# First raw-Bass version of a gated cross-attention block plus top-2 MoE feed-forward, with hand-placed semaphores and rolled loops on all five engines

A Trainium2 kernel in raw Bass, reviewed for correctness before it was run.

## The reference

~~~python
import numpy as np
import jax
import jax.numpy as jnp
def _softmax(x, axis=-1):
    return jax.nn.softmax(x, axis=axis)
def _gelu(x):
    return jax.nn.gelu(x, approximate=True)
def _silu(x):
    return jax.nn.silu(x)
def _sigmoid(x):
    return jax.nn.sigmoid(x)
def _layernorm(x, axis=-1, eps=1e-05):
    m = jnp.mean(x, axis=axis, keepdims=True)
    v = jnp.var(x, axis=axis, keepdims=True)
    return (x - m) / jnp.sqrt(v + eps)
def _scatter_add(tgt, idx, src, axis=0):
    return tgt.at[idx].add(src)
def _segment_sum(src, seg, n):
    return jax.ops.segment_sum(src, seg, n)
kernel_name = 'mk_flamingo_gated_d1_seqx_r8_f60df6'
def setup_inputs(seed: int=0):
    np.random.seed(seed)
    _w = jnp.asarray
    def _rec_inputs():
        import jax
        import jax.numpy as jnp
        _rk = jax.random.key(seed)
        x = -0.0003929 + 0.9999 * jax.random.normal(jax.random.fold_in(_rk, 1), (16, 100, 128), jnp.float32)
        _lenS = 100 - jax.random.randint(jax.random.fold_in(_rk, 7), (16,), 0, max(1, 100 // 4) + 1, jnp.int32)
        _lenS2 = 1444 - jax.random.randint(jax.random.fold_in(_rk, 8), (16,), 0, max(1, 1444 // 4) + 1, jnp.int32)
        _ctx_1024P = jax.random.normal(jax.random.fold_in(_rk, 11), (16, 16, 128), jnp.float32)
        _ctx_1024c = jax.random.dirichlet(jax.random.fold_in(_rk, 511), 0.3 * jnp.ones((16,), jnp.float32), (16, 1444))
        _ctx_1024t = jnp.einsum('bsk,bkd->bsd', _ctx_1024c, _ctx_1024P)
        _ctx_1024t = _ctx_1024t * jax.lax.rsqrt(jnp.mean(jnp.square(_ctx_1024t)) + 1e-12) * 0.953939
        ctx_1024 = 2.81802e-05 + 1.00001 * (_ctx_1024t + 0.3 * jax.random.normal(jax.random.fold_in(_rk, 611), (16, 1444, 128), jnp.float32))
        _validS = jnp.arange(100)[None, :] < _lenS[:, None]
        _validS2 = jnp.arange(1444)[None, :] < _lenS2[:, None]
        _causal = jnp.tril(jnp.ones((100, 100), dtype=bool))
        mask_BxS2_fk0 = jnp.where(jnp.broadcast_to(_validS2[:, :], (16, 1444)), 0.0, 1.0).astype(jnp.float32)
        _g = jax.random.normal(jax.random.fold_in(_rk, 9001), (2, 1), jnp.float32)
        _g = jnp.sign(_g) * jnp.maximum(jnp.abs(_g), 1.0) + (_g == 0) * 1.0
        g_xattn = _g[0]
        g_ffn = _g[1]
        return (x, ctx_1024, mask_BxS2_fk0, g_xattn, g_ffn)
    x, ctx_1024, mask_BxS2_fk0, g_xattn, g_ffn = _rec_inputs()
    def _L0_xattn_setup():
        import jax, jax.numpy as jnp
        import numpy as np
        B, LQ, LK, D = (8, 256, 256, 128)
        key = jax.random.key(seed)
        k1, k2, k3, k4, k5 = jax.random.split(key, 5)
        inp = jax.random.normal(k1, (B, LQ, D), dtype=jnp.float32)
        memory = jax.random.normal(k2, (B, LK, D), dtype=jnp.float32)
        mask = (jax.random.uniform(k3, (B, LK)) < 0.15).astype(jnp.float32)
        w_input = jax.random.uniform(k4, (1, D), dtype=jnp.float32, minval=-1.0 / np.sqrt(D), maxval=1.0 / np.sqrt(D))
        dot_scale = jax.random.uniform(k5, (D,), dtype=jnp.float32, minval=0.0, maxval=1.0 / np.sqrt(D))
        return {'input': inp, 'memory': memory, 'mask': mask, 'w_input': w_input, 'dot_scale': dot_scale}
    _L0_xattn_all = _L0_xattn_setup()
    _L0_xattn_in = {k: v for k, v in _L0_xattn_all.items() if k in ('w_input', 'dot_scale')}
    del _L0_xattn_all
    def _L0_ffn_setup():
        import jax, jax.numpy as jnp
        import numpy as np
        B, S, D, F, E, TOPK = (4, 256, 128, 512, 8, 2)
        def _moe_forward(x, W_router, W_gate, W_up, W_down):
            logits = jnp.einsum('bsd,ed->bse', x, W_router)
            probs = jax.nn.softmax(logits, axis=-1)
            gates, indices = jax.lax.top_k(probs, TOPK)
            gates = gates / jnp.sum(gates, axis=-1, keepdims=True)
            weights = jnp.sum(gates[..., None] * jax.nn.one_hot(indices, E, dtype=x.dtype), axis=-2)
            weights_e = jnp.moveaxis(weights, -1, 0)
            def body(acc, params):
                wg, wu, wd, wt = params
                gate = jax.nn.silu(jnp.einsum('bsd,fd->bsf', x, wg))
                up = jnp.einsum('bsd,fd->bsf', x, wu)
                y = jnp.einsum('bsf,df->bsd', gate * up, wd)
                return (acc + wt[..., None] * y, None)
            out, _ = jax.lax.scan(body, jnp.zeros_like(x), (W_gate, W_up, W_down, weights_e))
            return out
        key = jax.random.key(seed)
        k1, k2, k3, k4, k5 = jax.random.split(key, 5)
        x = jax.random.normal(k1, (B, S, D), dtype=jnp.float32)
        W_router = jax.random.normal(k2, (E, D), dtype=jnp.float32) / np.sqrt(D)
        W_gate = jax.random.normal(k3, (E, F, D), dtype=jnp.float32) / np.sqrt(D)
        W_up = jax.random.normal(k4, (E, F, D), dtype=jnp.float32) / np.sqrt(D)
        W_down = jax.random.normal(k5, (E, D, F), dtype=jnp.float32) / np.sqrt(F)
        return {'x': x, 'W_router': W_router, 'W_gate': W_gate, 'W_up': W_up, 'W_down': W_down}
    _L0_ffn_all = _L0_ffn_setup()
    _L0_ffn_in = {k: v for k, v in _L0_ffn_all.items() if k in ('W_router', 'W_gate', 'W_up', 'W_down')}
    del _L0_ffn_all
    return {'x': x, 'ctx_1024': ctx_1024, 'mask_BxS2_fk0': mask_BxS2_fk0, 'g_xattn': g_xattn, 'g_ffn': g_ffn, 'L0_xattn_w_input': _L0_xattn_in['w_input'], 'L0_xattn_dot_scale': _L0_xattn_in['dot_scale'], 'L0_ffn_W_router': _L0_ffn_in['W_router'], 'L0_ffn_W_gate': _L0_ffn_in['W_gate'], 'L0_ffn_W_up': _L0_ffn_in['W_up'], 'L0_ffn_W_down': _L0_ffn_in['W_down']}
def reference(x, ctx_1024, mask_BxS2_fk0, g_xattn, g_ffn, L0_xattn_w_input, L0_xattn_dot_scale, L0_ffn_W_router, L0_ffn_W_gate, L0_ffn_W_up, L0_ffn_W_down):
    import jax
    import jax.numpy as jnp
    def _L0_xattn_ref(input, memory, mask, w_input, dot_scale):
        import jax, jax.numpy as jnp
        import numpy as np
        B, LQ, LK, D = (8, 256, 256, 128)
        input_dot = jnp.einsum('bqd,od->bqo', input, w_input)
        cross_dot = jnp.einsum('bqd,bkd->bqk', input * dot_scale, memory)
        att = input_dot + cross_dot - 1e+30 * mask[:, None, :]
        weight_one = jax.nn.softmax(att, axis=-1)
        output_one = jnp.einsum('bqk,bkd->bqd', weight_one, memory)
        return output_one
    def _L0_ffn_ref(x, W_router, W_gate, W_up, W_down):
        import jax, jax.numpy as jnp
        import numpy as np
        B, S, D, F, E, TOPK = (4, 256, 128, 512, 8, 2)
        def _moe_forward(x, W_router, W_gate, W_up, W_down):
            logits = jnp.einsum('bsd,ed->bse', x, W_router)
            probs = jax.nn.softmax(logits, axis=-1)
            gates, indices = jax.lax.top_k(probs, TOPK)
            gates = gates / jnp.sum(gates, axis=-1, keepdims=True)
            weights = jnp.sum(gates[..., None] * jax.nn.one_hot(indices, E, dtype=x.dtype), axis=-2)
            weights_e = jnp.moveaxis(weights, -1, 0)
            def body(acc, params):
                wg, wu, wd, wt = params
                gate = jax.nn.silu(jnp.einsum('bsd,fd->bsf', x, wg))
                up = jnp.einsum('bsd,fd->bsf', x, wu)
                y = jnp.einsum('bsf,df->bsd', gate * up, wd)
                return (acc + wt[..., None] * y, None)
            out, _ = jax.lax.scan(body, jnp.zeros_like(x), (W_gate, W_up, W_down, weights_e))
            return out
        return _moe_forward(x, W_router, W_gate, W_up, W_down)
    x = x + jnp.tanh(g_xattn[0]) * _L0_xattn_ref(_layernorm(x, axis=-1), ctx_1024, mask_BxS2_fk0, L0_xattn_w_input, L0_xattn_dot_scale)
    x = x + jnp.tanh(g_ffn[0]) * _L0_ffn_ref(_layernorm(x, axis=-1), L0_ffn_W_router, L0_ffn_W_gate, L0_ffn_W_up, L0_ffn_W_down)
    return x
_drawn_inputs = setup_inputs
def setup_inputs(seed=0):
    import zlib
    import numpy as np
    out = dict(_drawn_inputs(seed))
    spreads = {}
    factors = {}
    for name, (base, spread) in spreads.items():
        noise = np.random.default_rng([zlib.crc32(name.encode()), seed]).standard_normal(out[name].shape)
        drawn = base * np.exp(spread * noise) if base else spread * noise
        out[name] = jnp.asarray(drawn.astype(out[name].dtype))
    for name, factor in factors.items():
        out[name] = (out[name] * factor).astype(out[name].dtype)
    return out
~~~

## The kernel

A first version; none has passed the check yet.

The kernel fuses layer norm, masked cross-attention over 1444 keys, a tanh-gated residual, a second layer norm, top-2 routing over eight experts and the gated MoE output. Attention is software-pipelined over batches with a four-slot context ring, ping-pong PSUM banks for the transposes, and evacuation split between ScalarE and VectorE. The input dot product is folded into the keys as `ctx*dot_scale + w_input`. The feed-forward phase keeps all expert weights resident and streams gate/up matmuls, SiLU, weighting, transpose and down-projection per expert.

~~~python
from contextlib import ExitStack
import concourse.bass as bass
from concourse import mybir
ALU = mybir.AluOpType
ACT = mybir.ActivationFunctionType
F32 = mybir.dt.float32
I32 = mybir.dt.int32
X = mybir.AxisListType.X
P = 128
CHUNKS = 12
GROUPS = 3
GROUP = CHUNKS // GROUPS
RING = 4
NEG = -1e30
LOWEST = -3.0e38
EPS = 1e-5
def key_order(keys):
    full, extra = divmod(keys, CHUNKS)
    rows = [full + (c < extra) for c in range(CHUNKS)]
    starts = [sum(rows[:c]) for c in range(CHUNKS)]
    return rows, starts
def build(nc, x, ctx, mask, g_xattn, g_ffn, w_input, dot_scale, w_router, w_gate, w_up, w_down, out):
    B, Q, D = x.shape
    K = ctx.shape[1]
    E = w_router.shape[1]
    F = w_gate.shape[2]
    FC = F // P
    rows, starts = key_order(K)
    full = K // CHUNKS
    extra = K - full * CHUNKS
    group_start = [starts[g * GROUP] for g in range(GROUPS)] + [K]
    assert D == P and Q + GROUP * Q <= 512 and B % RING == 0
    mask_scaled = nc.dram_tensor("mask_scaled", [B, K], F32).ap()
    with ExitStack() as stack:
        def sb(name, shape, dt=F32):
            return stack.enter_context(nc.sbuf_tensor(name, shape, dt))
        def sem(name):
            return stack.enter_context(nc.semaphore(name))
        psum = stack.enter_context(nc.psum_tensor("psum", [P, 8, 512], F32))
        scores_ps = psum[:, 0:3, :].rearrange("p a n -> p (a n)")
        ctxT_ps = [psum[:, 3, :], psum[:, 4, :]]
        probsT_ps = [psum[:, 5, :], psum[:, 6, :]]
        attn_ps = psum[:, 7, 0:D]
        identity = sb("identity", [P, P])
        identity_pad = sb("identity_pad", [1, 1])
        x_all = sb("x_all", [Q, B, D])
        x2_all = sb("x2_all", [Q, B, D])
        mask_rows = sb("mask_rows", [B, K])
        mask_neg = sb("mask_neg", [B, K])
        maskb = sb("maskb", [Q, 2, K])
        wi_col = sb("wi_col", [P, 1])
        ds_col = sb("ds_col", [P, 1])
        gates_in = sb("gates_in", [P, 2])
        tanh_g = sb("tanh_g", [P, 2])
        wr_sb = sb("wr_sb", [P, E])
        wg_sb = sb("wg_sb", [P, E, F])
        wu_sb = sb("wu_sb", [P, E, F])
        wd_sb = sb("wd_sb", [P, E, FC, D])
        ctx_sb = [sb(f"ctx_sb{s}", [full + 1, CHUNKS, D]) for s in range(RING)]
        ctxT = sb("ctxT", [P, K])
        stats1 = sb("stats1", [Q, 6])
        mv1 = sb("mv1", [Q, 2])
        rstd1 = sb("rstd1", [Q, 1])
        var1 = sb("var1", [Q, 1])
        var2 = sb("var2", [Q, 1])
        power = sb("power", [Q, 1])
        xn = sb("xn", [Q, 2, D])
        qT = sb("qT", [P, 2, Q])
        scores = sb("scores", [Q, 2, K])
        probs = sb("probs", [Q, 2, K])
        probsT = sb("probsT", [P, CHUNKS, Q])
        rowmax = sb("rowmax", [Q, 2])
        negmax = sb("negmax", [Q, 2])
        rowsum = sb("rowsum", [Q, 2])
        recip = sb("recip", [Q, 2])
        gain = sb("gain", [Q, 2])
        stats2 = sb("stats2", [Q, 6])
        mv2 = sb("mv2", [Q, 2])
        rstd2 = sb("rstd2", [Q, 1])
        xn2 = sb("xn2", [Q, 2, D])
        xT2 = sb("xT2", [P, 2, Q])
        logits = sb("logits", [Q, B, E])
        expert_i = sb("expert_i", [Q, B, E], I32)
        expert_m8 = sb("expert_m8", [Q, B, E])
        eq = sb("eq", [Q, B, E])
        first = sb("first", [Q, B, E])
        second = sb("second", [Q, B, E])
        rest = sb("rest", [Q, B, E])
        weights = sb("weights", [Q, B, E])
        m1 = sb("m1", [Q, B])
        m2 = sb("m2", [Q, B])
        idx = sb("idx", [Q, B])
        t2 = sb("t2", [Q, B])
        t1 = sb("t1", [Q, B])
        den = sb("den", [Q, B])
        gate1 = sb("gate1", [Q, B])
        gate2 = sb("gate2", [Q, B])
        xT_all = sb("xT_all", [P, B, Q])
        xT_e = sb("xT_e", [P, 2, Q])
        sil = sb("sil", [Q, 2, F])
        hid = sb("hid", [Q, 2, F])
        hidT = sb("hidT", [P, 2, FC, Q])
        out_sb = sb("out_sb", [Q, 2, D])
        x_loaded = sem("x_loaded")
        small_loaded = sem("small_loaded")
        mask_raw = sem("mask_raw")
        mask_scaled_done = sem("mask_scaled_done")
        mask_stored = sem("mask_stored")
        mask_loaded = [sem(f"mask_loaded{s}") for s in range(2)]
        ctx_loaded = [sem(f"ctx_loaded{s}") for s in range(RING)]
        weights_loaded = sem("weights_loaded")
        identity_zeroed = sem("identity_zeroed")
        identity_done = sem("identity_done")
        var1_done = sem("var1_done")
        var2_done = sem("var2_done")
        power_set = sem("power_set")
        setup_done = sem("setup_done")
        tanh_done = sem("tanh_done")
        stats1_done = sem("stats1_done")
        mv1_done = sem("mv1_done")
        rstd1_done = sem("rstd1_done")
        xn_done = sem("xn_done")
        qT_raw = sem("qT_raw")
        qT_done = sem("qT_done")
        ctxT_raw = sem("ctxT_raw")
        ctxT_act = sem("ctxT_act")
        ctxT_dve = sem("ctxT_dve")
        scores_raw = sem("scores_raw")
        scores_done = sem("scores_done")
        negmax_done = sem("negmax_done")
        probs_done = sem("probs_done")
        probsT_raw = sem("probsT_raw")
        probsT_done = sem("probsT_done")
        attn_raw = sem("attn_raw")
        recip_done = sem("recip_done")
        gain_done = sem("gain_done")
        x2_done = sem("x2_done")
        stats2_done = sem("stats2_done")
        mv2_done = sem("mv2_done")
        rstd2_done = sem("rstd2_done")
        xn2_done = sem("xn2_done")
        xT2_raw = sem("xT2_raw")
        xT2_done = sem("xT2_done")
        logits_raw = sem("logits_raw")
        logits_done = sem("logits_done")
        iota_done = sem("iota_done")
        route_step = sem("route_step")
        t2_done = sem("t2_done")
        xTe_done = sem("xTe_done")
        gu_done = sem("gu_done")
        sil_done = sem("sil_done")
        hid_done = sem("hid_done")
        hidT_raw = sem("hidT_raw")
        hidT_done = sem("hidT_done")
        y_done = sem("y_done")
        out_done = sem("out_done")
        out_stored = sem("out_stored")
        def wait(eng, semaphore, value):
            if not isinstance(value, int) or value > 0:
                eng.wait_ge(semaphore, value)
        def over_batches(eng, step):
            step(0, 0)
            step(0, 1)
            with eng.Fori(0, (B - RING) // RING) as i:
                for k in range(2, RING + 2):
                    step(i, k)
            for k in range(B - RING + 2, B):
                step(0, k)
        def apart(eng):
            eng.wait_ge(setup_done, 1)
        block = stack.enter_context(nc.Block())
        @block.sync
        def _(sp):
            def load_ctx(b, slot):
                sp.dma_start(ctx_sb[slot][0:full, :, :],
                             ctx[b, 0:full * CHUNKS, :].rearrange("(p c) d -> p c d", c=CHUNKS)).then_inc(ctx_loaded[slot], 16)
                sp.dma_start(ctx_sb[slot][full:full + 1, 0:extra, :],
                             ctx[b, full * CHUNKS:K, :].rearrange("(p c) d -> p c d", p=1)).then_inc(ctx_loaded[slot], 16)
            def load_mask(b, slot):
                sp.dma_start(maskb[:, slot, :], mask_scaled[b, :].partition_broadcast(Q)).then_inc(mask_loaded[slot], 16)
            sp.dma_start(mask_rows[:, :], mask).then_inc(mask_raw, 16)
            sp.dma_start(x_all[:, 0:1, :], x[0:1, :, :].rearrange("b q d -> q b d")).then_inc(x_loaded, 16)
            load_ctx(0, 0)
            sp.dma_start(x_all[:, 1:B, :], x[1:B, :, :].rearrange("b q d -> q b d")).then_inc(x_loaded, 16)
            load_ctx(1, 1)
            sp.wait_ge(mask_scaled_done, 1)
            sp.dma_start(mask_scaled, mask_neg[:, :]).then_inc(mask_stored, 16)
            sp.wait_ge(mask_stored, 16)
            load_mask(0, 0)
            load_mask(1, 1)
            load_ctx(2, 2)
            load_ctx(3, 3)
            with sp.Fori(0, (B - RING) // RING) as i:
                for k in range(RING):
                    sp.wait_ge(scores_done, i * RING + k + 1)
                    load_mask(i * RING + (k + 2), k % 2)
                    sp.wait_ge(attn_raw, i * RING + k + 1)
                    load_ctx(i * RING + (k + RING), k)
            for k in range(B - RING, B - 2):
                sp.wait_ge(scores_done, k + 1)
                load_mask(k + 2, k % 2)
            for b in range(B):
                sp.wait_ge(out_done, b + 1)
                sp.dma_start(out[b, :, :], out_sb[:, b % 2, :]).then_inc(out_stored, 16)
            sp.wait_ge(out_stored, 16 * B)
        @block.gpsimd
        def _(pool):
            nc.gpsimd.memset(identity[:, :], 0.0).then_inc(identity_zeroed, 1)
            pool.wait_ge(identity_zeroed, 1)
            nc.gpsimd.affine_select(out=identity[:, :], in_=identity[:, :], compare_op=ALU.not_equal, fill=1.0,
                                    base=0, pattern=[[-1, P]], channel_multiplier=1).then_inc(identity_done, 1)
            nc.gpsimd.iota(expert_i[:, :, :], pattern=[[0, B], [1, E]], base=-E, channel_multiplier=0).then_inc(iota_done, 1)
            nc.gpsimd.memset(power[:, :], -0.5).then_inc(power_set, 1)
            pool.wait_ge(power_set, 1)
            nc.gpsimd.memset(identity_pad[:, :], 0.0).then_inc(setup_done, 1)
            for mv, var, rstd, mv_done, var_done, rstd_done in ((mv1, var1, rstd1, mv1_done, var1_done, rstd1_done),
                                                                (mv2, var2, rstd2, mv2_done, var2_done, rstd2_done)):
                with pool.Fori(0, B) as b:
                    pool.wait_ge(mv_done, b + 1)
                    apart(pool)
                    nc.gpsimd.tensor_scalar(var[:, :], mv[:, 1:2], EPS, None, ALU.add).then_inc(var_done, 1)
                    pool.wait_ge(var_done, b + 1)
                    nc.gpsimd.tensor_tensor(rstd[:, :], var[:, :], power[:, :], ALU.pow).then_inc(rstd_done, 1)
        @block.scalar
        def _(act):
            act.dma_start(wi_col[:, :], w_input.rearrange("o d -> d o")).then_inc(small_loaded, 16)
            act.dma_start(ds_col[:, :], dot_scale.rearrange("(d o) -> d o", o=1)).then_inc(small_loaded, 16)
            act.dma_start(gates_in[:, 0:1], g_xattn.partition_broadcast(P)).then_inc(small_loaded, 16)
            act.dma_start(gates_in[:, 1:2], g_ffn.partition_broadcast(P)).then_inc(small_loaded, 16)
            act.dma_start(wr_sb[:, :], w_router).then_inc(weights_loaded, 16)
            act.dma_start(wg_sb[:, :, :], w_gate).then_inc(weights_loaded, 16)
            act.dma_start(wu_sb[:, :, :], w_up).then_inc(weights_loaded, 16)
            act.dma_start(wd_sb[:, :, :, :], w_down).then_inc(weights_loaded, 16)
            act.wait_ge(small_loaded, 64)
            nc.scalar.activation(tanh_g[:, :], gates_in[:, :], ACT.Tanh).then_inc(tanh_done, 1)
            def evacuate_ctxT(i, k):
                b = i * RING + k
                act.wait_ge(ctxT_raw, b * GROUPS + 1)
                wait(act, scores_raw, b)
                nc.scalar.activation(ctxT[:, 0:group_start[1]], ctxT_ps[(k * GROUPS) % 2][:, 0:group_start[1]],
                                     ACT.Identity, bias=wi_col[:, 0:1], scale=ds_col[:, 0:1]).then_inc(ctxT_act, 1)
            def evacuate_qT(i, k):
                b = i * RING + k
                act.wait_ge(qT_raw, b + 1)
                nc.scalar.activation(qT[:, k % 2, :], probsT_ps[((k - 2) * GROUPS) % 2][:, GROUP * Q:GROUP * Q + Q],
                                     ACT.Copy).then_inc(qT_done, 1)
            def evacuate_probsT(i, k, g):
                b = i * RING + k
                act.wait_ge(probsT_raw, b * GROUPS + g + 1)
                wait(act, attn_raw, b)
                n = rows[g * GROUP]
                nc.scalar.activation(probsT[0:n, g * GROUP:(g + 1) * GROUP, :],
                                     probsT_ps[(k * GROUPS + g) % 2][0:n, 0:GROUP * Q].rearrange("p (c q) -> p c q", c=GROUP),
                                     ACT.Copy).then_inc(probsT_done, 1)
            def step(i, k):
                b = i * RING + k
                if k > 0:
                    for g in range(GROUPS):
                        evacuate_probsT(i, k - 1, g)
                        if g == 0 and k + 1 < B:
                            evacuate_qT(i, k + 1)
                elif k + 1 < B:
                    evacuate_qT(i, k + 1)
                if k + 1 < B:
                    evacuate_ctxT(i, k + 1)
                act.wait_ge(negmax_done, b + 1)
                wait(act, probsT_raw, (b - 1) * GROUPS)
                nc.scalar.activation(probs[:, k % 2, :], scores[:, k % 2, :], ACT.Exp, bias=negmax[:, k % 2:k % 2 + 1],
                                     accum_out=rowsum[:, k % 2:k % 2 + 1]).then_inc(probs_done, 1)
            evacuate_qT(0, 0)
            evacuate_ctxT(0, 0)
            over_batches(act, step)
            for g in range(GROUPS):
                evacuate_probsT(0, B - 1, g)
            with act.Fori(0, B // 2) as i:
                for k in range(2):
                    b = i * 2 + k
                    act.wait_ge(xT2_raw, b + 1)
                    nc.scalar.activation(xT2[:, k, :], ctxT_ps[k][:, 0:Q], ACT.Copy).then_inc(xT2_done, 1)
            act.wait_ge(route_step, 10)
            nc.scalar.activation(t2[:, :], t1[:, :], ACT.Exp).then_inc(t2_done, 1)
            with act.Fori(0, B) as i:
                for e in range(E + 1):
                    n = i * E + e
                    if e < E:
                        act.wait_ge(gu_done, n + 1)
                        act.wait_ge(hid_done, n)
                        nc.scalar.activation(sil[:, e % 2, :], psum[0:Q, e % 2, :], ACT.Silu).then_inc(sil_done, 1)
                    if e > 0:
                        act.wait_ge(hidT_raw, n)
                        nc.scalar.activation(hidT[:, (e - 1) % 2, :, :], psum[:, 4 + (e - 1) % 2, 0:FC * Q].rearrange(
                            "p (c q) -> p c q", c=FC), ACT.Copy).then_inc(hidT_done, 1)
        @block.vector
        def _(dve):
            dve.wait_ge(mask_raw, 16)
            nc.vector.tensor_scalar(mask_neg[:, :], mask_rows[:, :], NEG, None, ALU.mult).then_inc(mask_scaled_done, 1)
            dve.wait_ge(small_loaded, 64)
            dve.wait_ge(tanh_done, 1)
            def layer_norm(i, k):
                b = i * RING + k
                dve.wait_ge(x_loaded, 16 if isinstance(i, int) and k == 0 else 32)
                wait(dve, mv1_done, b)
                nc.vector.bn_stats(stats1[:, :], x_all[:, b, :]).then_inc(stats1_done, 1)
                dve.wait_ge(stats1_done, b + 1)
                wait(dve, xn_done, b)
                apart(dve)
                nc.vector.bn_aggr(mv1[:, :], stats1[:, :]).then_inc(mv1_done, 1)
                dve.wait_ge(mv1_done, b + 1)
                dve.wait_ge(rstd1_done, b + 1)
                wait(dve, qT_raw, b - 1)
                nc.vector.tensor_scalar(xn[:, k % 2, :], x_all[:, b, :], mv1[:, 0:1], rstd1[:, 0:1],
                                        ALU.subtract, ALU.mult).then_inc(xn_done, 1)
            def evacuate_ctxT(i, k, g):
                b = i * RING + k
                dve.wait_ge(ctxT_raw, b * GROUPS + g + 1)
                n = group_start[g + 1] - group_start[g]
                nc.vector.tensor_scalar(ctxT[:, group_start[g]:group_start[g + 1]], ctxT_ps[(k * GROUPS + g) % 2][:, 0:n],
                                        ds_col[:, 0:1], wi_col[:, 0:1], ALU.mult, ALU.add).then_inc(ctxT_dve, 1)
            def residual(i, k):
                b = i * RING + k
                s = slice(k % 2, k % 2 + 1)
                dve.wait_ge(probs_done, b + 1)
                nc.vector.reciprocal(recip[:, s], rowsum[:, s]).then_inc(recip_done, 1)
                dve.wait_ge(recip_done, b + 1)
                nc.vector.tensor_scalar(gain[:, s], recip[:, s], tanh_g[0:Q, 0:1], None, ALU.mult).then_inc(gain_done, 1)
                dve.wait_ge(gain_done, b + 1)
                dve.wait_ge(attn_raw, b + 1)
                nc.vector.scalar_tensor_tensor(out=x2_all[:, b, :], in0=attn_ps[0:Q, :], scalar=gain[:, s], in1=x_all[:, b, :],
                                               op0=ALU.mult, op1=ALU.add).then_inc(x2_done, 1)
            def step(i, k):
                b = i * RING + k
                if k + 1 < B:
                    layer_norm(i, k + 1)
                s = slice(k % 2, k % 2 + 1)
                dve.wait_ge(scores_raw, b + 1)
                dve.wait_ge(mask_loaded[k % 2], i * (16 * RING // 2) + 16 * (k // 2 + 1))
                wait(dve, probs_done, b - 1)
                apart(dve)
                nc.vector.tensor_tensor_reduce(out=scores[:, k % 2, :], in0=scores_ps[0:Q, 0:K], in1=maskb[:, k % 2, :],
                                               scale=1.0, scalar=LOWEST, op0=ALU.add, op1=ALU.max,
                                               accum_out=rowmax[:, s]).then_inc(scores_done, 1)
                dve.wait_ge(scores_done, b + 1)
                nc.vector.tensor_scalar(negmax[:, s], rowmax[:, s], -1.0, None, ALU.mult).then_inc(negmax_done, 1)
                if k + 1 < B:
                    evacuate_ctxT(i, k + 1, 1)
                    evacuate_ctxT(i, k + 1, 2)
                if k > 0:
                    residual(i, k - 1)
            layer_norm(0, 0)
            evacuate_ctxT(0, 0, 1)
            evacuate_ctxT(0, 0, 2)
            over_batches(dve, step)
            residual(0, B - 1)
            def norm2(i, k, n):
                b = i * 2 + k
                dve.wait_ge(x2_done, b + 1)
                nc.vector.bn_stats(stats2[:, :], x2_all[:, b, :]).then_inc(stats2_done, 1)
                dve.wait_ge(stats2_done, b + 1)
                apart(dve)
                nc.vector.bn_aggr(mv2[:, :], stats2[:, :]).then_inc(mv2_done, 1)
                dve.wait_ge(mv2_done, b + 1)
                dve.wait_ge(rstd2_done, b + 1)
                nc.vector.tensor_scalar(xn2[:, k, :], x2_all[:, b, :], mv2[:, 0:1], rstd2[:, 0:1],
                                        ALU.subtract, ALU.mult).then_inc(xn2_done, 1)
                dve.wait_ge(xn2_done, b + 1)
                dve.wait_ge(logits_raw, b + 1)
                nc.vector.tensor_copy(logits[:, b, :], probsT_ps[k][0:Q, 0:E]).then_inc(logits_done, 1)
                nc.vector.tensor_copy(xT_all[:, b, :], xT2[:, k, :]).then_inc(logits_done, 1)
            with dve.Fori(0, B // 2) as i:
                for k in range(2):
                    norm2(i, k, 0)
            steps = [0]
            def link(ins):
                steps[0] += 1
                ins.then_inc(route_step, 1)
                dve.wait_ge(route_step, steps[0])
            def wide(a):
                return a[:, :].unsqueeze(2).to_broadcast([Q, B, E])
            dve.wait_ge(logits_done, 2 * B)
            dve.wait_ge(iota_done, 1)
            link(nc.vector.tensor_copy(expert_m8[:, :, :], expert_i[:, :, :]))
            link(nc.vector.tensor_reduce(m1[:, :], logits[:, :, :], axis=X, op=ALU.max))
            link(nc.vector.tensor_tensor(eq[:, :, :], logits[:, :, :], wide(m1), ALU.is_equal))
            link(nc.vector.tensor_tensor(eq[:, :, :], eq[:, :, :], expert_m8[:, :, :], ALU.mult))
            link(nc.vector.tensor_reduce(idx[:, :], eq[:, :, :], axis=X, op=ALU.min))
            link(nc.vector.tensor_tensor(first[:, :, :], expert_m8[:, :, :], wide(idx), ALU.is_equal))
            link(nc.vector.scalar_tensor_tensor(out=rest[:, :, :], in0=first[:, :, :], scalar=LOWEST, in1=logits[:, :, :],
                                                op0=ALU.mult, op1=ALU.add))
            link(nc.vector.tensor_reduce(m2[:, :], rest[:, :, :], axis=X, op=ALU.max))
            link(nc.vector.tensor_tensor(eq[:, :, :], rest[:, :, :], wide(m2), ALU.is_equal))
            link(nc.vector.tensor_tensor(t1[:, :], m2[:, :], m1[:, :], ALU.subtract))
            link(nc.vector.tensor_tensor(eq[:, :, :], eq[:, :, :], expert_m8[:, :, :], ALU.mult))
            link(nc.vector.tensor_reduce(idx[:, :], eq[:, :, :], axis=X, op=ALU.min))
            link(nc.vector.tensor_tensor(second[:, :, :], expert_m8[:, :, :], wide(idx), ALU.is_equal))
            dve.wait_ge(t2_done, 1)
            link(nc.vector.tensor_scalar(den[:, :], t2[:, :], 1.0, None, ALU.add))
            link(nc.vector.reciprocal(gate1[:, :], den[:, :]))
            link(nc.vector.tensor_tensor(gate2[:, :], gate1[:, :], t2[:, :], ALU.mult))
            link(nc.vector.tensor_tensor(first[:, :, :], first[:, :, :], wide(gate1), ALU.mult))
            link(nc.vector.tensor_tensor(second[:, :, :], second[:, :, :], wide(gate2), ALU.mult))
            link(nc.vector.tensor_tensor(weights[:, :, :], first[:, :, :], second[:, :, :], ALU.add))
            with dve.Fori(0, B // 2) as i:
                for k in range(2):
                    b = i * 2 + k
                    wait(dve, y_done, b)
                    nc.vector.tensor_copy(xT_e[:, k, :], xT_all[:, b, :]).then_inc(xTe_done, 1)
                    for e in range(E):
                        n = b * E + e
                        dve.wait_ge(sil_done, n + 1)
                        wait(dve, hidT_raw, n)
                        nc.vector.scalar_tensor_tensor(
                            out=hid[:, e % 2, :], in0=sil[:, e % 2, :], scalar=weights[:, b, e:e + 1],
                            in1=psum[0:Q, 2 + e % 2, :], op0=ALU.mult, op1=ALU.mult).then_inc(hid_done, 1)
                    dve.wait_ge(y_done, b + 1)
                    dve.wait_ge(out_stored, b * 16)
                    nc.vector.scalar_tensor_tensor(out=out_sb[:, k, :], in0=psum[0:Q, 6, 0:D], scalar=tanh_g[0:Q, 1:2],
                                                   in1=x2_all[:, b, :], op0=ALU.mult, op1=ALU.add).then_inc(out_done, 1)
        @block.tensor
        def _(pe):
            pe.wait_ge(identity_done, 1)
            def transpose_q(i, k):
                b = i * RING + k
                pe.wait_ge(xn_done, b + 1)
                nc.tensor.transpose(probsT_ps[((k - 2) * GROUPS) % 2][:, GROUP * Q:GROUP * Q + Q], xn[:, k % 2, :],
                                    identity[0:Q, 0:Q]).then_inc(qT_raw, 1)
            def transpose_ctx(i, k):
                b = i * RING + k
                slot = k % RING
                pe.wait_ge(ctx_loaded[slot], i * 32 + 32 * (k // RING + 1))
                for g in range(GROUPS):
                    if g == 2:
                        pe.wait_ge(ctxT_act, b + 1)
                    else:
                        wait(pe, ctxT_dve, 2 * b - 1 + g)
                    for c in range(g * GROUP, (g + 1) * GROUP):
                        at = starts[c] - group_start[g]
                        last = nc.tensor.transpose(ctxT_ps[(k * GROUPS + g) % 2][:, at:at + rows[c]],
                                                   ctx_sb[slot][0:rows[c], c, :], identity[0:rows[c], 0:rows[c]])
                    last.then_inc(ctxT_raw, 1)
            def score(i, k):
                b = i * RING + k
                pe.wait_ge(qT_done, b + 1)
                pe.wait_ge(ctxT_act, b + 1)
                pe.wait_ge(ctxT_dve, 2 * b + 2)
                wait(pe, scores_done, b)
                for n in range(0, K, 512):
                    m = min(512, K - n)
                    last = nc.tensor.matmul(scores_ps[0:Q, n:n + m], qT[:, k % 2, :], ctxT[:, n:n + m], start=True, stop=True)
                last.then_inc(scores_raw, 1)
            def transpose_probs(i, k, q_too):
                b = i * RING + k
                pe.wait_ge(probs_done, b + 1)
                for g in range(GROUPS):
                    wait(pe, probsT_done, b * GROUPS + g - 1)
                    for c in range(g * GROUP, (g + 1) * GROUP):
                        at = (c - g * GROUP) * Q
                        last = nc.tensor.transpose(probsT_ps[(k * GROUPS + g) % 2][0:rows[c], at:at + Q],
                                                   probs[:, k % 2, starts[c]:starts[c] + rows[c]], identity[0:Q, 0:Q])
                    last.then_inc(probsT_raw, 1)
                    if g == 0 and q_too:
                        transpose_q(i, k + 2)
            def attend(i, k):
                b = i * RING + k
                wait(pe, x2_done, b)
                for g in range(GROUPS):
                    pe.wait_ge(probsT_done, b * GROUPS + g + 1)
                    for c in range(g * GROUP, (g + 1) * GROUP):
                        last = nc.tensor.matmul(attn_ps[0:Q, :], probsT[0:rows[c], c, :], ctx_sb[k % RING][0:rows[c], c, :],
                                                start=(c == 0), stop=(c == CHUNKS - 1))
                last.then_inc(attn_raw, 1)
            def step(i, k):
                score(i, k)
                if k > 0:
                    transpose_probs(i, k - 1, k + 1 < B)
                elif k + 1 < B:
                    transpose_q(i, k + 1)
                if k + 1 < B:
                    transpose_ctx(i, k + 1)
                if k > 0:
                    attend(i, k - 1)
            transpose_q(0, 0)
            transpose_ctx(0, 0)
            over_batches(pe, step)
            transpose_probs(0, B - 1, False)
            attend(0, B - 1)
            pe.wait_ge(weights_loaded, 64)
            pe.wait_ge(x2_done, B)
            with pe.Fori(0, B // 2) as i:
                for k in range(2):
                    b = i * 2 + k
                    pe.wait_ge(xn2_done, b + 1)
                    nc.tensor.transpose(ctxT_ps[k][:, 0:Q], xn2[:, k, :], identity[0:Q, 0:Q]).then_inc(xT2_raw, 1)
                    pe.wait_ge(xT2_done, b + 1)
                    nc.tensor.matmul(probsT_ps[k][0:Q, 0:E], xT2[:, k, :], wr_sb[:, :], start=True, stop=True).then_inc(logits_raw, 1)
            pe.wait_ge(route_step, 19)
            def gate_up(b, k, e, n):
                wait(pe, hid_done, n - 1 if isinstance(n, int) else n)
                nc.tensor.matmul(psum[0:Q, e % 2, :], xT_e[:, k, :], wg_sb[:, e, :], start=True, stop=True)
                nc.tensor.matmul(psum[0:Q, 2 + e % 2, :], xT_e[:, k, :], wu_sb[:, e, :], start=True, stop=True).then_inc(gu_done, 1)
            def down(b, e, n):
                pe.wait_ge(hid_done, n + 1)
                for c in range(FC):
                    last = nc.tensor.transpose(psum[:, 4 + e % 2, c * Q:(c + 1) * Q], hid[:, e % 2, c * P:(c + 1) * P], identity[0:Q, 0:Q])
                last.then_inc(hidT_raw, 1)
                pe.wait_ge(hidT_done, n + 1)
                if e == 0:
                    wait(pe, out_done, b)
                for c in range(FC):
                    last = nc.tensor.matmul(psum[0:Q, 6, 0:D], hidT[:, e % 2, c, :], wd_sb[:, e, c, :],
                                            start=(e == 0 and c == 0), stop=(e == E - 1 and c == FC - 1))
                if e == E - 1:
                    last.then_inc(y_done, 1)
            with pe.Fori(0, B // 2) as i:
                for k in range(2):
                    b = i * 2 + k
                    pe.wait_ge(xTe_done, b + 1)
                    for e in range(E):
                        gate_up(b, k, e, b * E + e)
                        down(b, e, b * E + e)
_IN = ["x", "ctx", "mask", "g_xattn", "g_ffn", "w_input", "dot_scale", "w_router", "w_gate", "w_up", "w_down"]
def kernel(**inputs):
    import numpy as np
    import concourse.bacc as bacc
    from concourse.bass_utils import run_bass_kernel_spmd
    a = {k: np.asarray(v) for k, v in inputs.items()}
    mask = a["mask_BxS2_fk0"]
    K = mask.shape[1]
    rows, _ = key_order(K)
    order = np.concatenate([np.arange(rows[c]) * CHUNKS + c for c in range(CHUNKS)])
    E, F, D = a["L0_ffn_W_gate"].shape
    laid = {
        "x": a["x"],
        "ctx": a["ctx_1024"],
        "mask": mask[:, order],
        "g_xattn": a["g_xattn"],
        "g_ffn": a["g_ffn"],
        "w_input": a["L0_xattn_w_input"],
        "dot_scale": a["L0_xattn_dot_scale"],
        "w_router": a["L0_ffn_W_router"].T,
        "w_gate": a["L0_ffn_W_gate"].transpose(2, 0, 1),
        "w_up": a["L0_ffn_W_up"].transpose(2, 0, 1),
        "w_down": a["L0_ffn_W_down"].reshape(E, D, F // P, P).transpose(3, 0, 2, 1),
    }
    nc = bacc.Bacc("TRN2", target_bir_lowering=False, num_devices=1)
    arrays, args = {}, []
    for name in _IN:
        v = np.ascontiguousarray(laid[name])
        arrays[f"in_{name}"] = v
        args.append(nc.dram_tensor(f"in_{name}", v.shape, mybir.dt.from_np(v.dtype), kind="ExternalInput").ap())
    out = nc.dram_tensor("out_0", a["x"].shape, F32, kind="ExternalOutput").ap()
    build(nc, *args, out)
    r = run_bass_kernel_spmd(nc, [arrays], core_ids=[0])
    return r.results[0]["out_0"]
~~~

## The check

The check is the build for the chip, then a run in the instruction-level simulator with its race detector on. The run must end, and the outputs must be finite and agree with the reference within bounds. The ways it can end:

A. it passes
B. a data race: two accesses to the same memory (SBUF, PSUM or DRAM) that nothing orders, a PSUM bank conflict among them
C. a semaphore race: a wait that different increments can meet, or an increment or clear that is not ordered with a wait and can change what the wait sees
D. deadlock or hang: instructions wait on each other for ever, whether the build finds the cycle, the simulator stops, or the run times out
E. NaN or inf turns up in an output or on the way
F. wrong values: finite, but they differ from the reference by more than the check allows
G. a read of memory that was never written or still holds another tile's data, or an access out of bounds
H. the build refuses the kernel: no space, an operand or instruction that the hardware rules do not allow, or a check of the builder such as low-precision accumulation
I. the chip stops the program with an error

## The review, before the run

**Layout and space.** K=1444 gives rows of 121×4 and 120×8, with group starts 0, 484, 964 and 1444. Each group fits a 512-column bank. The host `order` (p*12+c) matches both `load_ctx` rearranges. SBUF totals about 172 KiB per partition. Safe.

**Context and mask loads.** `ctx_loaded[slot]` gains 32 per use, and the wait `i * 32 + 32 * (k // RING + 1)` matches through batch 15 (128). Mask slots wait for 32i+16(k//2+1), which also matches. Refills follow `attn_raw` and `scores_done`. Safe.

**Layer norm.** `stats1`, `mv1`, `var1` and `rstd1` are single-buffered. They are chained by `mv1_done`, `var1_done`, `rstd1_done` and `xn_done`, and the Pool loop follows the same chain. Safe.

**`x_loaded`.** Batch 0 waits for 16 while the second x DMA, on the same semaphore, may already be in flight. The Trainium skill's DMA page warns that a later DMA's early engine increments can fill such a count. This is a possible semaphore race.

**Attention PSUM.** Scores (banks 0-2), ctxT (3/4) and attention (7) are ordered by `scores_done`, `ctxT_act`/`ctxT_dve` and `x2_done`. The query transpose is weaker. `transpose_q(i, k + 2)` writes columns 400:500 of the bank holding group 0, just after `probsT_raw` lets ScalarE read columns 0:400. Bytes are disjoint, but the skill's PSUM page counts any two engines on one bank and quadrant as a collision. Group 2 also does not wait for `qT_done` before writing that bank. This is a real suspicion for B.

**Attention progress.** Steps 0 to 2 were traced on SP, PE, ACT, DVE and Pool. Every wait has an earlier producer, and no cycle was found.

**Routing.** Links count to 19. ACT waits for 10 (`t1`) and PE for 19. Negative expert indices with a min reduction choose the lowest tied index, as top_k does. Masked scores stay finite at -1e30, and no row is fully masked. Safe.

**Feed-forward order: the least trusted place.** PE runs, per expert, `gate_up(b, k, e, b * E + e)` and then `down(b, e, b * E + e)`. Inside `down` it transposes `hid`, raises `hidT_raw`, then blocks on `pe.wait_ge(hidT_done, n + 1)`. ACT runs one expert ahead: in trip e it first does `act.wait_ge(gu_done, n + 1)` and SiLU(e), and only afterwards evacuates `hidT` for e-1.

With numbers for batch 0:
- PE issues gate_up(0), so gu_done=1.
- ACT at e=0 does SiLU(0), so sil_done=1. The `if e > 0` branch is skipped.
- DVE computes hid(0), so hid_done=1. It then waits for sil_done≥2.
- PE in down(0) transposes, so hidT_raw=1. It then waits for hidT_done≥1.
- ACT at e=1 waits for gu_done≥2 before it can reach the evacuation that raises hidT_done to 1.

gu_done becomes 2 only in gate_up(1), which PE issues after down(0). PE waits on ACT and ACT waits on PE, while DVE and SP wait behind them. No other instruction increments `gu_done` or `hidT_done`. ACT's skew needs PE to issue gate_up(e+1) before down(e), and PE has no such prefetch. The cycle does not depend on timing or data.

**Remaining feed-forward buffers.** Gate/up banks 0-3, `hidT` banks 4/5, the y bank 6 and `out_sb` have adequate waits if the order were repaired. `out_stored` is waited to b*16, so output stores are serialised.

The kernel cannot finish. The doubt is whether the bank sharing or `x_loaded` is reported earlier, since both occur in the attention phase.

A 1%, B 23%, C 9%, D 61%, E 1%, F 1%, G 1%, H 3%, I 0%.

Forecast: D

## The result

The version failed with a semaphore race.

~~~text
SemaphoreRace: DVE (I-531) waits for semaphore $100 x_loaded >= 16, which can be met by SP (I-53) (incremented it to 16) and also by SP (I-56) (incremented it to 32): on hardware the wait may pass after either.
~~~

## The repair

A later version passed the same check. Against the failing version:

~~~diff
--- before.py
+++ after.py
@@ -42,7 +42,6 @@
         probsT_ps = [psum[:, 5, :], psum[:, 6, :]]
         attn_ps = psum[:, 7, 0:D]
         identity = sb("identity", [P, P])
-        identity_pad = sb("identity_pad", [1, 1])
         x_all = sb("x_all", [Q, B, D])
         x2_all = sb("x2_all", [Q, B, D])
         mask_rows = sb("mask_rows", [B, K])
@@ -101,7 +100,8 @@
         hid = sb("hid", [Q, 2, F])
         hidT = sb("hidT", [P, 2, FC, Q])
         out_sb = sb("out_sb", [Q, 2, D])
-        x_loaded = sem("x_loaded")
+        x_first = sem("x_first")
+        x_rest = sem("x_rest")
         small_loaded = sem("small_loaded")
         mask_raw = sem("mask_raw")
         mask_scaled_done = sem("mask_scaled_done")
@@ -114,7 +114,6 @@
         var1_done = sem("var1_done")
         var2_done = sem("var2_done")
         power_set = sem("power_set")
-        setup_done = sem("setup_done")
         tanh_done = sem("tanh_done")
         stats1_done = sem("stats1_done")
         mv1_done = sem("mv1_done")
@@ -167,7 +166,7 @@
             for k in range(B - RING + 2, B):
                 step(0, k)
         def apart(eng):
-            eng.wait_ge(setup_done, 1)
+            eng.nop(nofuse=True)
         block = stack.enter_context(nc.Block())
         @block.sync
         def _(sp):
@@ -179,9 +178,9 @@
             def load_mask(b, slot):
                 sp.dma_start(maskb[:, slot, :], mask_scaled[b, :].partition_broadcast(Q)).then_inc(mask_loaded[slot], 16)
             sp.dma_start(mask_rows[:, :], mask).then_inc(mask_raw, 16)
-            sp.dma_start(x_all[:, 0:1, :], x[0:1, :, :].rearrange("b q d -> q b d")).then_inc(x_loaded, 16)
+            sp.dma_start(x_all[:, 0:1, :], x[0:1, :, :].rearrange("b q d -> q b d")).then_inc(x_first, 16)
             load_ctx(0, 0)
-            sp.dma_start(x_all[:, 1:B, :], x[1:B, :, :].rearrange("b q d -> q b d")).then_inc(x_loaded, 16)
+            sp.dma_start(x_all[:, 1:B, :], x[1:B, :, :].rearrange("b q d -> q b d")).then_inc(x_rest, 16)
             load_ctx(1, 1)
             sp.wait_ge(mask_scaled_done, 1)
             sp.dma_start(mask_scaled, mask_neg[:, :]).then_inc(mask_stored, 16)
@@ -212,7 +211,6 @@
             nc.gpsimd.iota(expert_i[:, :, :], pattern=[[0, B], [1, E]], base=-E, channel_multiplier=0).then_inc(iota_done, 1)
             nc.gpsimd.memset(power[:, :], -0.5).then_inc(power_set, 1)
             pool.wait_ge(power_set, 1)
-            nc.gpsimd.memset(identity_pad[:, :], 0.0).then_inc(setup_done, 1)
             for mv, var, rstd, mv_done, var_done, rstd_done in ((mv1, var1, rstd1, mv1_done, var1_done, rstd1_done),
                                                                 (mv2, var2, rstd2, mv2_done, var2_done, rstd2_done)):
                 with pool.Fori(0, B) as b:
@@ -256,9 +254,10 @@
                 b = i * RING + k
                 if k > 0:
                     for g in range(GROUPS):
+                        if g == 0 and k + 1 < B:
+                            act.wait_ge(probsT_raw, (b - 1) * GROUPS + 1)
+                            evacuate_qT(i, k + 1)
                         evacuate_probsT(i, k - 1, g)
-                        if g == 0 and k + 1 < B:
-                            evacuate_qT(i, k + 1)
                 elif k + 1 < B:
                     evacuate_qT(i, k + 1)
                 if k + 1 < B:
@@ -284,7 +283,7 @@
                     n = i * E + e
                     if e < E:
                         act.wait_ge(gu_done, n + 1)
-                        act.wait_ge(hid_done, n)
+                        act.wait_ge(hid_done, n - 1 if e > 0 else n)
                         nc.scalar.activation(sil[:, e % 2, :], psum[0:Q, e % 2, :], ACT.Silu).then_inc(sil_done, 1)
                     if e > 0:
                         act.wait_ge(hidT_raw, n)
@@ -298,7 +297,7 @@
             dve.wait_ge(tanh_done, 1)
             def layer_norm(i, k):
                 b = i * RING + k
-                dve.wait_ge(x_loaded, 16 if isinstance(i, int) and k == 0 else 32)
+                dve.wait_ge(x_first if k == 0 else x_rest, 16)
                 wait(dve, mv1_done, b)
                 nc.vector.bn_stats(stats1[:, :], x_all[:, b, :]).then_inc(stats1_done, 1)
                 dve.wait_ge(stats1_done, b + 1)
@@ -407,7 +406,7 @@
                     for e in range(E):
                         n = b * E + e
                         dve.wait_ge(sil_done, n + 1)
-                        wait(dve, hidT_raw, n)
+                        wait(dve, hidT_raw, n - 1 if e > 0 else n)
                         nc.vector.scalar_tensor_tensor(
                             out=hid[:, e % 2, :], in0=sil[:, e % 2, :], scalar=weights[:, b, e:e + 1],
                             in1=psum[0:Q, 2 + e % 2, :], op0=ALU.mult, op1=ALU.mult).then_inc(hid_done, 1)
@@ -452,13 +451,13 @@
                 pe.wait_ge(probs_done, b + 1)
                 for g in range(GROUPS):
                     wait(pe, probsT_done, b * GROUPS + g - 1)
+                    if g == 0 and q_too:
+                        transpose_q(i, k + 2)
                     for c in range(g * GROUP, (g + 1) * GROUP):
                         at = (c - g * GROUP) * Q
                         last = nc.tensor.transpose(probsT_ps[(k * GROUPS + g) % 2][0:rows[c], at:at + Q],
                                                    probs[:, k % 2, starts[c]:starts[c] + rows[c]], identity[0:Q, 0:Q])
                     last.then_inc(probsT_raw, 1)
-                    if g == 0 and q_too:
-                        transpose_q(i, k + 2)
             def attend(i, k):
                 b = i * RING + k
                 wait(pe, x2_done, b)
@@ -494,7 +493,7 @@
                     nc.tensor.matmul(probsT_ps[k][0:Q, 0:E], xT2[:, k, :], wr_sb[:, :], start=True, stop=True).then_inc(logits_raw, 1)
             pe.wait_ge(route_step, 19)
             def gate_up(b, k, e, n):
-                wait(pe, hid_done, n - 1 if isinstance(n, int) else n)
+                wait(pe, hid_done, n - 1 if e > 0 else n)
                 nc.tensor.matmul(psum[0:Q, e % 2, :], xT_e[:, k, :], wg_sb[:, e, :], start=True, stop=True)
                 nc.tensor.matmul(psum[0:Q, 2 + e % 2, :], xT_e[:, k, :], wu_sb[:, e, :], start=True, stop=True).then_inc(gu_done, 1)
             def down(b, e, n):
@@ -514,9 +513,11 @@
                 for k in range(2):
                     b = i * 2 + k
                     pe.wait_ge(xTe_done, b + 1)
-                    for e in range(E):
-                        gate_up(b, k, e, b * E + e)
-                        down(b, e, b * E + e)
+                    for e in range(E + 1):
+                        if e < E:
+                            gate_up(b, k, e, b * E + e)
+                        if e > 0:
+                            down(b, e - 1, b * E + e - 1)
 _IN = ["x", "ctx", "mask", "g_xattn", "g_ffn", "w_input", "dot_scale", "w_router", "w_gate", "w_up", "w_down"]
 def kernel(**inputs):
     import numpy as np
~~~

## Which parts matter

Each of these was run through the same check:

- only the part of the repair at lines 410 to 455 (from `wait(dve, hidT_raw, n)`) of the failing version: failed with a semaphore race, as before
- only the part of the repair at lines 460 to 519 (from `if g == 0 and q_too:`) of the failing version: failed with a semaphore race, as before
- the repair without its part at lines 117 to 170 (from `setup_done = sem("setup_done")`) of the failing version: deadlocked ("DeadlockException: Deadlock detected! / simulate(): machine quiescent with 35 timeline(s) still parked — deadlock: /   core 0 I-1175: parked on DeviceAcquire { device: Engine { engine: PE, component: WAIT_STAGE }, role: OTHER, parts: DeviceParts { mask: 65535, mode: 0 } }")
- the repair without its part at lines 410 to 455 (from `wait(dve, hidT_raw, n)`) of the failing version: deadlocked ("DeadlockException: Deadlock detected! / simulate(): machine quiescent with 21 timeline(s) still parked — deadlock: /   core 0 I-1231: parked on DeviceAcquire { device: Engine { engine: PE, component: WAIT_STAGE }, role: OTHER, parts: DeviceParts { mask: 65535, mode: 0 } }")
- the repair without its part at lines 460 to 519 (from `if g == 0 and q_too:`) of the failing version: failed with a data race ("PsumBankConflict: PSUM bank conflict (core 0): Activation READ(psum) and the earlier PE WRITE(psum) both use PSUM bank 5, partitions 0-31, and nothing orders them: the earlier instruction is PE instruction #38 and engine Activation is only synchronized with PE instructions through #37. Two engines may not access one 2048-byte PSUM bank within the same 32-partition quadrant at the same time, reads included and whether or not their bytes overlap (here partitions 0-127 on PE and 0-127 on Activation): the bank is one single-ported RAM per partition and the h")

## Why

**The fault.** SP issues both x loads on one semaphore, with only the two context DMAs of `load_ctx(0, 0)` between them and no wait:

`sp.dma_start(x_all[:, 0:1, :], ...).then_inc(x_loaded, 16)`
`sp.dma_start(x_all[:, 1:B, :], ...).then_inc(x_loaded, 16)`

In the first layer norm, DVE waits for a partial total: `dve.wait_ge(x_loaded, 16 if isinstance(i, int) and k == 0 else 32)`. The semaphore ends at 32, so 16 is an intermediate value. Nothing makes the second load start after the first has landed, so the count does not say whose increments it holds.

The tool says this: the wait for 16 "can be met by SP (I-53) (incremented it to 16) and also by SP (I-56) (incremented it to 32)". The numbers fit the code. The first x load, two context DMAs and the second x load are four consecutive SP DMAs, I-53 to I-56. The wait for 32 used by the other batches is the full total and is sound.

**What removes it.** `x_first` and `x_rest` give each load its own semaphore, and `dve.wait_ge(x_first if k == 0 else x_rest, 16)` waits for a full count. This is a cure: only the first load can now satisfy batch 0's wait. The two runs of other parts alone kept `x_loaded` and failed as before. The three runs that leave out one other part contain the split, and none reports this race.

**What else the repair changes.** These edits have nothing to do with the reported message.

- *Query transpose.* The repair without lines 460 to 519 keeps the trailing `transpose_q(i, k + 2)` as well as the new leading one, and fails with a bank 5 conflict. Counting PE transposes and matmuls from 1, the last group-0 transpose in the first `transpose_probs` is #37 and carries `probsT_raw`; the trailing transpose is #38. That matches the message. The failing version has the same trailing line, so by reading it too leaves that transpose unordered with a ScalarE read of the bank (there the group-0 evacuation), behind the first fault. Moving the transpose ahead of `probsT_raw`, with ScalarE waiting on `probsT_raw` and evacuating qT before group 0, orders the two engines.
- *Feed-forward order.* In the old PE order, `down(e)` stands before `gate_up(e+1)` and waits for `hidT_done`. In ACT's order, the wait for `gu_done` and SiLU(e+1) stand before the evacuation that raises `hidT_done` for e. So PE waits for ACT's later instruction and ACT for PE's later one. The skewed PE loop breaks this cycle. No run above reaches it in isolation; it rests on the code (not run).
- *Waits changed to `n - 1`.* With the skewed loop, the old values form no cycle by reading. The new values look like added overlap (not run).

**Two runs that prove little.** The repair without lines 410 to 455 lacks the inserted `transpose_q` while the old call is already gone. ACT then waits for a `qT_raw` of 3 that never comes. The repair without lines 117 to 170 keeps `apart` waiting on `setup_done` after its only increment, the `identity_pad` memset, was removed. Both deadlocks come from splitting an edit whose pieces belong together.

**Not settled.** No run tests the x split alone, or whether replacing `apart`'s wait with a `nop` was needed. Waiting for 32 in batch 0 as well should also remove the race, at the price of loading all of x first (not run).

## On a chip

It can do harm. By the Trainium skill's DMA page, a 100-partition HWDGE copy uses 10 engines and the sequencer posts the other 6 counts at once, so two such loads in flight give 12 immediately and any four engine completions reach 16 while part of batch 0's x is still stale, which would corrupt that batch's layer norm. DVE's earlier waits on the mask, the small inputs and `tanh_done` may often hide it, but they order nothing about x.

## The review in hindsight

The review named the cause and chose another letter. It wrote of `x_loaded` that "a later DMA's early engine increments can fill such a count. This is a possible semaphore race", then gave C 9% and forecast D.

The step that went wrong is its close: "The doubt is whether the bank sharing or `x_loaded` is reported earlier, since both occur in the attention phase." That doubt could have been settled from the code. The wait for 16 is in `layer_norm(0, 0)`, before any attention matmul. Both loads are issued by SP without a wait in between, and the semaphore's total is 32. The condition for the report is therefore met on every run, ahead of everything in the feed-forward phase. "Possible" should have become "certain and first".

The feed-forward cycle was traced correctly with numbers, and the repair reorders PE as the review said was missing. The bank-sharing suspicion was also sound: a run that kept the trailing query transpose reported it in conflict with a ScalarE read of the same bank, although in that run ScalarE reads the query columns before the group-0 columns the review named. The forecast ranked the fault proved in most detail above the one met earliest, although the question was how the kernel fails first.

## What to carry to other kernels

When several DMAs that can be in flight together share one semaphore, a wait for less than their full total does not show which of them has landed; give a load that is waited for on its own its own semaphore or an ordering wait between the issues. When a kernel holds several faults, place each at the point of execution where it would be reported, and expect the earliest to hide the rest. Before reading a partial-repair run as evidence, check whether it merely split a move or removed a semaphore's only increment.
